# A change to a kernel

A Trainium2 kernel in Tile for eight cores. Each change is traced through the code before it is run; then its result is given, and at the end why.

## The inputs

From the reference program:

~~~python
kernel_name = 'mk_seq_postln_d1_jaxref_r4_0ec9a3'
~~~

The reference program's inputs, by name, type and shape, before any split over the cores:

~~~text
L0_attn_hidden_states: bfloat16 [4, 1024, 512]
L0_attn_Wq: bfloat16 [512, 512]
L0_attn_Wk: bfloat16 [512, 512]
L0_attn_Wv: bfloat16 [512, 512]
L0_attn_Wo: bfloat16 [512, 512]
L0_attn_learnable_bias: bfloat16 [32, 256]
L0_attn_softmax_offset: bfloat16 [32]
L0_ffn_weight: bfloat16 [512, 512]
L0_ffn_bias: bfloat16 [512]
~~~

## The kernel

This version passes the check below.

~~~python
import numpy as np
import ml_dtypes
import concourse.bass as bass
import concourse.tile as tile
from concourse import mybir
F32 = mybir.dt.float32
BF = mybir.dt.bfloat16
U32 = mybir.dt.uint32
ACT = mybir.ActivationFunctionType
ALU = mybir.AluOpType
AX = mybir.AxisListType
GROUPS = [list(range(8))]
S = 1024
D = 512
H = 16
HD = 16
NT = 4
S_BUFS, O_BUFS, M_BUFS, P_BUFS = 3, 1, 1, 8
def input_shard_spec():
    return {
        "L0_attn_hidden_states": (("core_a", "core_b"), None, None),
        "L0_attn_Wq": ("hbm", None),
        "L0_attn_Wk": ("hbm", None),
        "L0_attn_Wv": ("hbm", None),
        "L0_attn_learnable_bias": ("hbm", None),
        "L0_attn_softmax_offset": ("hbm",),
        "L0_ffn_weight": (("core_a", "core_b", "hbm"), None),
    }
def _tables():
    half = HD // 2
    inv = 1.0 / 10000.0 ** (np.arange(half, dtype=np.float32) / half)
    fr = np.outer(np.arange(S, dtype=np.float32), inv.astype(np.float32))
    c, s = np.cos(fr), np.sin(fr)
    p = np.arange(128) % HD
    cos = c[:, p % half].T
    sin = (np.where(p < half, -1.0, 1.0)[None, :] * s[:, p % half]).T
    cs = np.stack([cos, sin], axis=1)
    ident = np.eye(128)
    swap = np.zeros((128, 128))
    swap[np.arange(128), np.arange(128) ^ 8] = 1.0
    mats = np.stack([ident, ident[::-1], swap], axis=1)
    mask = np.zeros((128, 4, 128))
    mask[np.arange(128), np.arange(128) % 64 // HD, :] = 1.0
    f = lambda a: np.ascontiguousarray(a).astype(ml_dtypes.bfloat16)
    return f(cs), f(mats), f(mask)
class _Op:
    def __init__(self, eng, dur, fn, deps, prio, take, give, after, behind):
        self.behind = behind
        self.eng, self.dur, self.fn, self.deps, self.prio = eng, dur, fn, deps, prio
        self.take, self.give, self.after = take, give, after
        self.start = self.end = None
class _Plan:
    def __init__(self, tokens):
        self.ops = []
        self.tokens = {k: [0.0] * n for k, n in tokens.items()}
    def op(self, eng, dur, fn, deps=(), prio=0.0, take=None, give=None, after=0.0, behind=None):
        o = _Op(eng, dur, fn, [d for d in (*deps, behind) if d is not None], prio, take, give, after, behind)
        self.ops.append(o)
        return o
    def write(self):
        def lat(a, b):
            if a.eng is None:
                return 0.0
            if a.eng == b.eng:
                return 0.0 if a.eng == "PE" else 0.12
            return 0.25 if a.eng == "PE" else 0.18
        left, free = list(self.ops), {}
        while left:
            best = {}
            for o in left:
                if any(d.end is None for d in o.deps):
                    continue
                if o.take and not self.tokens[o.take]:
                    continue
                t = max([o.after, free.get(o.eng, 0.0)] + [d.end + lat(d, o) for d in o.deps if d is not o.behind])
                if o.take:
                    t = max(t, min(self.tokens[o.take]))
                best.setdefault(o.eng, []).append((t, o))
            assert best, "nothing can run"
            pick = None
            for eng, cand in best.items():
                m = min(t for t, _ in cand)
                t, o = min(((t, o) for t, o in cand if eng is None or t <= m + 0.2), key=lambda c: (c[1].prio, c[0]))
                if pick is None or t < pick[0]:
                    pick = (t, o)
            t, o = pick
            o.start, o.end = t, t + o.dur
            if o.eng is not None:
                free[o.eng] = o.end
            if o.take:
                self.tokens[o.take].remove(min(self.tokens[o.take]))
            if o.give:
                self.tokens[o.give].append(o.end + 0.1)
            left.remove(o)
        for o in sorted(self.ops, key=lambda o: o.start):
            if o.fn:
                o.fn()
def kernel(tc: tile.TileContext, ins: dict, outs: list) -> None:
    nc = tc.nc
    x = ins["L0_attn_hidden_states"]
    wq, wk, wv, wo = (ins["L0_attn_W" + c] for c in "qkvo")
    lb, off = ins["L0_attn_learnable_bias"], ins["L0_attn_softmax_offset"]
    wf, fb = ins["L0_ffn_weight"], ins["L0_ffn_bias"]
    out = outs[0]
    cs_np, mats_np, mask_np = _tables()
    cs_d = nc.inline_tensor(cs_np, name="rope_tab")
    mats_d = nc.inline_tensor(mats_np, name="mats_tab")
    mask_d = nc.inline_tensor(mask_np, name="mask_tab")
    pid = nc.partition_id()
    par = pid % 2
    bat = pid // 2
    from contextlib import ExitStack
    with ExitStack() as ctx, ExitStack() as body:
        cst = ctx.enter_context(tc.sbuf_pool(name="cst", bufs=1))
        wk2 = ctx.enter_context(tc.sbuf_pool(name="wk2", bufs=2))
        ppool = ctx.enter_context(tc.sbuf_pool(name="ppool", bufs=P_BUFS))
        qpool = ctx.enter_context(tc.sbuf_pool(name="qpool", bufs=4))
        ps_s = ctx.enter_context(tc.psum_pool(name="ps_s", bufs=S_BUFS))
        ps_o = ctx.enter_context(tc.psum_pool(name="ps_o", bufs=O_BUFS))
        ps_m = ctx.enter_context(tc.psum_pool(name="ps_m", bufs=M_BUFS))
        ROWL = 512
        epad = nc.dram_tensor("epad_d", [H, ROWL], BF)
        def ctile(shape, dt, name):
            return cst.tile(shape, dt, name=name)
        xr = x[0]
        lbt = ctile([H, 256], BF, "lbt")
        nc.scalar.dma_start(out=lbt[:], in_=lb[:, :])
        offb = ctile([128, H], BF, "offb")
        nc.scalar.dma_start(out=offb[:], in_=off[:].unsqueeze(0).to_broadcast([128, H]))
        wkT = ctile([128, 4, 256], BF, "wkT")
        wqT = ctile([128, 4, 256], BF, "wqT")
        wvT = ctile([128, 4, 256], BF, "wvT")
        woT = ctile([128, 4, 512], BF, "woT")
        xT = [ctile([128, 4, 256], BF, f"xT{t}") for t in range(NT)]
        cs = ctile([128, 2, S], BF, "cs")
        mats = ctile([128, 3, 128], BF, "mats")
        mask = ctile([128, 4, 128], BF, "mask")
        ident, flip, swap = mats[:, 0, :], mats[:, 1, :], mats[:, 2, :]
        nc.sync.dma_start_transpose(out=xT[0][:], in_=xr[0:256, :])
        nc.sync.dma_start_transpose(out=wkT[:], in_=wk[:, :])
        nc.scalar.dma_start(out=mats[:], in_=mats_d[:, :, :])
        nc.scalar.dma_start(out=cs[:, :, 0:256], in_=cs_d[:, :, 0:256])
        nc.sync.dma_start_transpose(out=wqT[:], in_=wq[:, :])
        nc.scalar.dma_start(out=mask[:], in_=mask_d[:, :, :])
        nc.sync.dma_start_transpose(out=wvT[:], in_=wv[:, :])
        mhalf = ctile([128, 1], F32, "mhalf")
        nc.vector.memset(mhalf[:], -0.5)
        dummy = ctile([128, 1], F32, "dummy")
        nc.scalar.activation(dummy[:], mhalf[:], ACT.Exp)
        warm = ctile([128, 512], BF, "warm")
        nc.gpsimd.memset(warm[:], 0.0)
        wps = ps_s.tile([128, 2, 512], F32, name="S")
        for i in range(9):
            nc.tensor.matmul(wps[:, i % 2, :], lhsT=warm[:, 0:128], rhs=warm[:], start=True, stop=True)
        ev = ctile([H, ROWL], BF, "ev")
        nc.vector.memset(ev[:, 0:128], 1.0)
        nc.vector.memset(ev[:, 384:ROWL], 0.0)
        nc.scalar.activation(ev[:, 128:384], lbt[:, ::-1], ACT.Exp)
        expoff = ctile([128, H], F32, "expoff")
        nc.scalar.activation(expoff[:], offb[:], ACT.Exp)
        one_if = ctile([128, 2], BF, "one_if")
        nc.vector.memset(one_if[:], 1.0)
        lbmax = ctile([H, 1], F32, "lbmax")
        nc.scalar.dma_start(out=epad[:, :], in_=ev[:])
        eb = ctile([128, H, 384], BF, "eb")
        for h0 in range(0, H, 8):
            base = epad[:, :]
            nc.scalar.dma_start(
                out=eb[:, h0 : h0 + 8, :],
                in_=bass.AP(tensor=base.tensor, offset=base.offset + h0 * ROWL,
                            ap=[[1, 128], [ROWL, 8], [1, 384]]),
            )
        nc.sync.dma_start_transpose(out=xT[1][:], in_=xr[256:512, :])
        nc.sync.dma_start(out=cs[:, :, 256:S], in_=cs_d[:, :, 256:S])
        for t in range(2, NT):
            nc.sync.dma_start_transpose(out=xT[t][:], in_=xr[256 * t : 256 * t + 256, :])
        nc.sync.dma_start_transpose(out=woT[:], in_=wo[:, :])
        wfr = ctile([64, 512], BF, "wfr")
        nc.sync.dma_start(out=wfr[:], in_=wf[:, :])
        fbias = ctile([128, 512], BF, "fbias")
        nc.sync.dma_start(out=fbias[:], in_=fb[:].unsqueeze(0).to_broadcast([128, 512]))
        xq = ctile([128, 3, 512], BF, "xq")
        for t in range(3):
            src = xr[256 * t : 256 * t + 256, :]
            nc.sync.dma_start(out=xq[:, t, :], in_=src[bass.ds(par * 128, 128), :])
        xh = ctile([128, 2, 256], BF, "xh")
        fbh = ctile([128, 256], BF, "fbh")
        for hf in range(2):
            cols = slice(256 * hf, 256 * hf + 256)
            nc.sync.dma_start(out=fbh[64 * hf : 64 * hf + 64, :], in_=fb[cols].unsqueeze(0).to_broadcast([64, 256]))
            for i in range(2):
                src = xr[128 * (6 + i) : 128 * (6 + i) + 128, cols]
                nc.sync.dma_start(out=xh[64 * hf : 64 * hf + 64, i, :], in_=src[bass.ds(par * 64, 64), :])
        E = mybir.EngineType
        wfT = ctile([128, 8, 4, 64], BF, "wfT")
        kT = [ctile([128, 2, 256], BF, f"kT{t}") for t in range(NT)]
        qm = {}
        V = [ctile([128, 2, H, 17], BF, f"V{t}") for t in range(NT)]
        for t in range(NT):
            nc.gpsimd.memset(V[t][:, :, :, 16:17], 1.0)
        den_all = ctile([128, 8, H], F32, "den_all")
        mine_a = [ctile([128, 2, 2, 128], BF, f"mine_a{t}") for t in range(NT)]
        every_o = [ctile([128, 8, 512], BF, f"every_o{t}") for t in range(3)] + [
            ctile([128, 8, 256], BF, f"every_o{n}") for n in (6, 7)]
        every_a = [ctile([128, 8, 512], BF, f"every_a{t}") for t in range(3)] + [
            ctile([128, 8, 256], BF, "every_a6"), ctile([128, 8, 258], BF, "every_a7")]
        mine_a7 = ctile([128, 258], BF, "mine_a7")
        unsafe = ctile([128, 2], F32, "unsafe")
        coll = []
        def open_collective():
            cc = body.enter_context(tc.collective(
                replica_groups=GROUPS, sems=11,
                shared_outs=[wfT[:]] + [e[:] for e in every_a + every_o]))
            coll.extend([cc, iter(cc.sems)])
        def gather(dst, src):
            cc, sems = coll
            sem = next(sems)
            inc = cc.remote_dma_broadcast_einops(dst, src, remote_sem=sem, repeat="R p f -> S p R f")
            cc.wait_inc(sem, inc, acquire=[dst])
        plan = _Plan({"S": S_BUFS, "P": P_BUFS, "O": O_BUFS, "M": M_BUFS, "Q": 4})
        op = plan.op
        box = {}
        def mm(ps, lhsT, rhs, start, stop):
            nc.tensor.matmul(ps, lhsT=lhsT, rhs=rhs, start=start, stop=stop)
        arrive = {"xT0": 5.6, "xT1": 9.5, "xT2": 14.0, "xT3": 16.0}
        k_op, v_op, q_op = [None] * NT, [None] * NT, [None] * 8
        def project_parts(t, key, w, wT, hold, prio, dep):
            part = lambda c: ps_of(key)[:, 256 * c : 256 * c + 256]
            def ps_of(key):
                return box[key]
            def first():
                if hold == "M":
                    box[key] = ps_m.tile([128, 512], F32, name="misc")[:]
                else:
                    box[key] = ps_s.tile([128, 2, 512], F32, name="S")[:, 0, :]
                half(0)
            def half(c):
                for k in range(4):
                    if w == "v":
                        mm(part(c), xT[t][:, k, 128 * c : 128 * c + 128], wT[:, k, :], k == 0, k == 3)
                    else:
                        mm(part(c), wT[:, k, 128 * c : 128 * c + 128], xT[t][:, k, :], k == 0, k == 3)
            d = 0.55
            a = op("PE", d, first, [dep], prio, take=hold, after=max(arrive[f"xT{t}"], {"k": 5.6, "q": 6.0, "v": 7.5}[w]))
            return op("PE", d, lambda: half(1), [a], prio)
        def evac_kb(key, dep, prio):
            def f():
                kb = box["kb" + key] = wk2.tile([128, 2, 256], BF, name="kb" + key[0])
                nc.scalar.copy(kb[:].rearrange("p c r -> p (c r)"), box[key])
            return op("ACT", 0.48, f, [dep], prio)
        def rotate(t, key, kb, prio, eng, give, dst):
            tab = lambda i: cs[:, i : i + 1, 256 * t : 256 * t + 256].to_broadcast([128, 2, 256])
            def swap_f():
                mm(box[key], swap, box["kb" + key][:].rearrange("p c r -> p (c r)"), True, True)
            def m1_f():
                m1 = box["m1" + key] = wk2.tile([128, 2, 256], BF, name="m1" + key[0])
                (nc.gpsimd if eng == "POOL" else nc.vector).tensor_tensor(
                    out=m1[:], in0=box["kb" + key][:], in1=tab(0), op=ALU.mult)
            def m2_f():
                m2 = box["m2" + key] = wk2.tile([128, 2, 256], BF, name="m2" + key[0])
                nc.vector.tensor_tensor(
                    out=m2[:], in0=box[key].rearrange("p (c r) -> p c r", c=2), in1=tab(1), op=ALU.mult)
            def add_f():
                nc.vector.tensor_tensor(out=dst(), in0=box["m1" + key][:], in1=box["m2" + key][:], op=ALU.add)
            sw = op("PE", 0.3, swap_f, [kb], prio)
            m1 = op(eng, 1.15 if eng == "POOL" else 0.34, m1_f, [kb], prio)
            m2 = op("DVE", 0.61, m2_f, [sw], prio, give=give)
            return op("DVE", 0.34, add_f, [m1, m2], prio)
        def mask_op(n, dep, prio, eng):
            def f():
                qm[n] = qpool.tile([128, 2, 4, 128], BF, name="qm")
                (nc.gpsimd if eng == "POOL" else nc.vector).tensor_tensor(
                    out=qm[n][:], in0=box[f"qr{n // 2}"][:, :, n % 2, ::-1].unsqueeze(2).to_broadcast([128, 2, 4, 128]),
                    in1=mask[:].unsqueeze(1).to_broadcast([128, 2, 4, 128]), op=ALU.mult)
            return op(eng, 2.25 if eng == "POOL" else 0.62, f, [dep], prio, take="Q")
        def q_dst(t):
            def f():
                box[f"qr{t}"] = wk2.tile([128, 2, 2, 128], BF, name="qr")
                return box[f"qr{t}"][:].rearrange("p c a r -> p c (a r)")
            return f
        def evac_v(t, key, dep, prio, eng, give):
            def f():
                src = box[key].rearrange("p (a h d) -> p a h d", a=2, d=16)
                if eng == "ACT":
                    nc.scalar.copy(V[t][:, :, :, 0:16], src)
                else:
                    nc.vector.tensor_copy(V[t][:, :, :, 0:16], src)
            return op(eng, 0.5 if eng == "ACT" else 0.6, f, [dep], prio, give=give)
        units = [(n, jb, ch) for n in range(8) for jb in range(n, -1, -1) for ch in range(2)]
        NU = len(units)
        first_slot = {n: next(i for i, u in enumerate(units) if u[0] == n) for n in range(8)}
        for t in range(NT):
            base = {0: -20.0, 1: -3.0}.get(t, first_slot[2 * t] - 14.0)
            engs = {0: ("DVE", "DVE", "DVE"), 1: ("POOL", "DVE", "POOL")}.get(t, ("POOL", "POOL", "POOL"))
            qh, kh = {0: ("S", "S"), 1: ("S", "M")}.get(t, ("M", "M"))
            q_ps = project_parts(t, f"q{t}", "q", wqT, qh, base, None)
            k_ps = project_parts(t, f"k{t}", "k", wkT, kh, base + 1, q_ps)
            q_kb = evac_kb(f"q{t}", q_ps, base)
            k_kb = evac_kb(f"k{t}", k_ps, base + 1)
            qq = rotate(t, f"q{t}", q_kb, base, engs[0], qh, q_dst(t))
            k_op[t] = rotate(t, f"k{t}", k_kb, base + 1, "POOL", kh, lambda t=t: kT[t][:])
            q_op[2 * t] = mask_op(2 * t, qq, base + 1.5, engs[1])
            q_op[2 * t + 1] = mask_op(2 * t + 1, qq, base + 3, engs[2])
            v_ps = project_parts(t, f"v{t}", "v", wvT, "M", base + 3, k_ps)
            v_op[t] = evac_v(t, f"v{t}", v_ps, base + 3, "ACT" if t < 2 else "DVE", "M")
        def qk_f(u):
            n, jb, ch = units[u]
            def f():
                st = box["S", u] = ps_s.tile([128, 2, 512], F32, name="S")
                for b in range(2):
                    mm(st[:, b, :], kT[jb // 2][64 * b : 64 * b + 64, ch, 128 * (jb % 2) : 128 * (jb % 2) + 128],
                       qm[n][64 * b : 64 * b + 64, ch].rearrange("p h r -> p (h r)"), True, True)
            return f
        def exp_f(u):
            def f():
                P = box["P", u] = ppool.tile([128, 8, 128], BF, name="P")
                nc.scalar.activation(
                    P[:].rearrange("p h r -> p (h r)"), box.pop(("S", u))[:].rearrange("p b c -> p (b c)"),
                    ACT.Exp, scale=0.25)
            return f
        def eb_f(u):
            n, jb, ch = units[u]
            c0 = 128 * (2 - (n - jb))
            def f():
                P = box["P", u]
                nc.vector.tensor_tensor(out=P[:], in0=P[:], in1=eb[:, 8 * ch : 8 * ch + 8, c0 : c0 + 128], op=ALU.mult)
            return f
        def pv_f(u):
            n, jb, ch = units[u]
            first, last = jb == n and ch == 0, jb == 0 and ch == 1
            def f():
                if first:
                    box["O", n] = ps_o.tile([128, H, 17], F32, name="O")
                P = box.pop(("P", u))
                for h in range(8):
                    mm(box["O", n][:, 8 * ch + h, :], P[:, h, :], V[jb // 2][:, jb % 2, 8 * ch + h, :],
                       first and h == 0, last and h == 7)
            return f
        def normalise_f(n):
            def f():
                O = box.pop(("O", n))
                dn = den_all[:, n, :]
                nc.vector.tensor_tensor(out=dn, in0=O[:, :, 16], in1=expoff[:], op=ALU.add)
                rc = wk2.tile([128, H], F32, name="rc")
                nc.vector.reciprocal(rc[:], dn)
                attn = box["attn", n] = wk2.tile([128, 256], BF, name="attn")
                nc.vector.tensor_tensor(
                    out=attn[:].rearrange("p (h d) -> p h d", d=16),
                    in0=O[:, :, 0:16], in1=rc[:].unsqueeze(2).to_broadcast([128, H, 16]), op=ALU.mult)
            return f
        def flip_f(n):
            def f():
                st = ps_s.tile([128, 2, 512], F32, name="S")
                pt = box["flip", n] = st[:, 0, 0:256].rearrange("p (c r) -> p c r", c=2)
                attn = box.pop(("attn", n))
                for k in range(2):
                    mm(pt[:, k, :], attn[:, 128 * k : 128 * k + 128], flip, True, True)
            return f
        def unflip_f(n):
            if n == 7:
                dst = mine_a7[:, 0:256].rearrange("p (c r) -> p c r", c=2)
            else:
                dst = mine_a[n // 2][:, n % 2]
            return lambda: nc.vector.tensor_copy(dst, box.pop(("flip", n)))
        def check_f(tiles, col):
            def f():
                dn = den_all[:, tiles, :].rearrange("p n h -> p (n h)")
                k = dn.shape[1]
                lo, hi = wk2.tile([128, k], F32, name=f"lo{col}"), wk2.tile([128, k], F32, name=f"hi{col}")
                nc.vector.tensor_scalar(out=lo[:], in0=dn, scalar1=1e-12, scalar2=None, op0=ALU.is_gt)
                nc.vector.scalar_tensor_tensor(out=hi[:], in0=dn, scalar=1e30, in1=lo[:], op0=ALU.is_lt, op1=ALU.mult)
                nc.vector.tensor_reduce(out=unsafe[:, col : col + 1], in_=hi[:], axis=AX.X, op=ALU.min)
                if col:
                    nc.vector.tensor_scalar(out=mine_a7[:, 256:258], in0=unsafe[:, 0:1].to_broadcast([128, 2]),
                                            scalar1=unsafe[:, 1:2], scalar2=None, op0=ALU.mult)
            return f
        qk_prev = exp_prev = pv_prev = None
        got_a, flips = {}, {}
        opened = op("POOL", 0.1, open_collective, [], 10.0, after=19.0)
        for u, (n, jb, ch) in enumerate(units):
            qk = qk_prev = op("PE", 0.45, qk_f(u), [k_op[jb // 2], q_op[n]], u - 2.0, take="S", behind=qk_prev,
                              give="Q" if u + 1 == NU or units[u + 1][0] != n else None)
            e = exp_prev = op("ACT", 0.905, exp_f(u), [qk], u, take="P", give="S", behind=exp_prev)
            if n - jb < 3:
                e = op("DVE", 0.61, eb_f(u), [e], u, after=12.0)
            first, last = jb == n and ch == 0, jb == 0 and ch == 1
            pv = pv_prev = op("PE", 0.33, pv_f(u), [pv_prev, e, v_op[jb // 2]], u + 0.5, take="O" if first else None, give="P")
            if last:
                hot = -100.0 if n == 7 else u - 2.0
                nrm = op("DVE", 0.9, normalise_f(n), [pv], hot, give="O")
                fl = op("PE", 0.3, flip_f(n), [nrm], hot, take="S")
                flips[n] = op("DVE", 0.34, unflip_f(n), [fl], hot, give="S")
                if n == 6:
                    checked = op("DVE", 0.5, check_f(slice(0, 7), 0), [nrm], hot + 6.0)
                if n == 7:
                    checked = op("DVE", 0.3, check_f(slice(7, 8), 1), [nrm, checked], hot - 1.0)
                if n >= 6:
                    src = mine_a7[:] if n == 7 else mine_a[3][:, 0].rearrange("p c r -> p (c r)")
                    send = op("POOL", 0.3, lambda n=n, src=src: gather(every_a[n - 3][:], src),
                              [flips[n], checked, opened], -50.0)
                    got_a[n] = op(None, 3.0, None, [send])
                elif n % 2:
                    t = n // 2
                    send = op("POOL", 0.3, lambda t=t: gather(every_a[t][:], mine_a[t][:].rearrange("p a c r -> p (a c r)")),
                              [flips[n - 1], flips[n], opened], -50.0)
                    got_a[t] = op(None, 4.7, None, [send])
        g32 = lambda ap: ap.rearrange("p (g k) -> p g k", k=32)
        def quant_ops(src, outt, P, w, dep, prio, fast, tag):
            C = 1.5 * 2.0**22
            G = w // 32
            b32 = lambda ap: ap.unsqueeze(2).to_broadcast([P, G, 32])
            def T(name, w_, dt=F32):
                if (tag, name) not in box:
                    box[tag, name] = wk2.tile([P, w_], dt, name=name)
                return box[tag, name]
            def bits(o, i):
                nc.vector.tensor_scalar(out=o[:].bitcast(U32), in0=i.bitcast(U32), scalar1=0x7F800000,
                                        scalar2=None, op0=ALU.bitwise_and)
            def amax():
                am = T("q_am", G)
                nc.vector.tensor_reduce(out=am[:], in_=g32(src()), axis=AX.X, op=ALU.max, apply_absolute_value=True)
                if fast:
                    bits(T("q_e", w), src())
                nc.vector.tensor_scalar_max(am[:], am[:], 1.1754943508222875e-38)
                bits(T("q_sc", G), am[:])
            if fast:
                def f2():
                    e, sc, s4 = T("q_e", w), T("q_sc", G), T("q_s4", G)
                    nc.vector.tensor_scalar_mul(s4[:], sc[:], 0.25 * C)
                    nc.vector.tensor_scalar_mul(T("q_hi", G)[:], sc[:], 1.5)
                    nc.vector.tensor_scalar_mul(T("q_lo", G)[:], sc[:], -1.5)
                    nc.vector.scalar_tensor_tensor(out=g32(e[:]), in0=g32(e[:]), scalar=C, in1=b32(s4[:]),
                                                   op0=ALU.mult, op1=ALU.max)
                def f4():
                    r, e = T("q_r", w), T("q_e", w)
                    nc.vector.tensor_tensor(out=r[:], in0=e[:], in1=src(), op=ALU.add)
                    nc.vector.tensor_tensor(out=r[:], in0=r[:], in1=e[:], op=ALU.subtract)
                    nc.vector.tensor_tensor(out=g32(r[:]), in0=g32(r[:]), in1=b32(T("q_hi", G)[:]), op=ALU.min)
                    nc.vector.tensor_tensor(out=g32(outt()), in0=g32(r[:]), in1=b32(T("q_lo", G)[:]), op=ALU.max)
                k = w / 512
                o = op("DVE", 0.45 + 0.95 * k, amax, [dep], prio)
                o = op("DVE", 0.45 + 0.6 * k, f2, [o], prio)
                return op("DVE", 0.4 + 2.5 * k, f4, [o], prio)
            def f1():
                amax()
                nc.vector.tensor_scalar(out=T("q_inv", G)[:].bitcast(U32), in0=T("q_sc", G)[:].bitcast(U32),
                                        scalar1=0x7F000000, scalar2=-1, op0=ALU.subtract, op1=ALU.mult)
            def f2():
                nc.gpsimd.tensor_tensor(out=g32(T("q_x", w)[:]), in0=g32(src()), in1=b32(T("q_inv", G)[:]), op=ALU.mult)
            def f3():
                e = T("q_e", w)
                bits(e, T("q_x", w)[:])
                nc.vector.tensor_scalar(out=e[:], in0=e[:], scalar1=0.25, scalar2=C, op0=ALU.max, op1=ALU.mult)
            def f4():
                x_, e = T("q_x", w), T("q_e", w)
                nc.gpsimd.tensor_tensor(out=x_[:], in0=x_[:], in1=e[:], op=ALU.add)
                nc.gpsimd.tensor_tensor(out=T("q_b", w, BF)[:], in0=x_[:], in1=e[:], op=ALU.subtract)
            def f5():
                nc.vector.tensor_scalar(out=T("q_b", w, BF)[:], in0=T("q_b", w, BF)[:], scalar1=1.5, scalar2=-1.5,
                                        op0=ALU.min, op1=ALU.max)
            def f6():
                nc.gpsimd.tensor_tensor(out=g32(outt()), in0=g32(T("q_b", w, BF)[:]), in1=b32(T("q_sc", G)[:]), op=ALU.mult)
            o = op("DVE", 1.2, f1, [dep], prio)
            o = op("POOL", 1.25, f2, [o], prio + 1)
            o = op("DVE", 0.8, f3, [o], prio + 2)
            o = op("POOL", 2.5, f4, [o], prio + 3)
            o = op("DVE", 0.21, f5, [o], prio + 4)
            return op("POOL", 1.25, f6, [o], prio + 4)
        wfT_m = ctile([128, 4, 64], BF, "wfT_m")
        def ffn_weight(prio):
            def f0():
                box["wff"] = wk2.tile([64, 512], F32, name="x1")
                nc.gpsimd.tensor_copy(box["wff"][:], wfr[:])
            def out():
                if "wfq" not in box:
                    box["wfq"] = wk2.tile([64, 512], BF, name="aq")
                return box["wfq"][:]
            def tr():
                pt = box["wfp"] = ps_m.tile([128, 4, 64], BF, name="misc")
                for k in range(4):
                    nc.tensor.transpose(pt[:, k, :], box["wfq"][:, 128 * k : 128 * k + 128], ident[0:64, 0:64])
            o = op("POOL", 0.6, f0, [], prio, after=20.0)
            o = quant_ops(lambda: box["wff"][:], out, 64, 512, o, prio, True, "w")
            o = op("PE", 0.3, tr, [o], prio, take="M")
            o = op("DVE", 0.25, lambda: nc.vector.tensor_copy(wfT_m[:], box["wfp"][:]), [o], prio, give="M")
            o = op("POOL", 0.3, lambda: gather(
                wfT[:].rearrange("p s k n -> p s (k n)"), wfT_m[:].rearrange("p k n -> p (k n)")), [o, opened], prio)
            return op(None, 4.7, None, [o])
        def norm_ops(key, y, dst, dep, prio, w, stats):
            def f1():
                stats()
                mv = box["mv", key] = wk2.tile([128, 2], F32, name="bmv")
                if w == 512:
                    st = wk2.tile([128, 6], F32, name="bst")
                    nc.vector.bn_stats(st[:], y()[:])
                else:
                    st = wk2.tile([128, 2, 6], F32, name="bst2")
                    nc.vector.bn_stats(st[:, 0, :], y()[:])
                    nc.vector.tensor_copy(st[0:64, 1, :], st[64:128, 0, :])
                    nc.vector.tensor_copy(st[64:128, 1, :], st[0:64, 0, :])
                nc.vector.bn_aggr(mv[:], st[:])
            def f2():
                mv = box["mv", key]
                ve = wk2.tile([128, 1], F32, name="ve")
                nc.gpsimd.tensor_scalar_add(ve[:], mv[:, 1:2], 1e-5)
                rs = box["rs", key] = wk2.tile([128, 1], F32, name="rs")
                nc.gpsimd.tensor_tensor(out=rs[:], in0=ve[:], in1=mhalf[:], op=ALU.pow)
            def f3():
                mv, rs = box["mv", key], box["rs", key]
                nc.vector.tensor_scalar(out=dst(), in0=y()[:], scalar1=mv[:, 0:1], scalar2=rs[:],
                                        op0=ALU.subtract, op1=ALU.mult)
            o = op("DVE", 1.55 if w == 512 else 1.25, f1, [dep], prio, give="M")
            o = op("POOL", 0.85, f2, [o], prio)
            return op("DVE", 0.46 if w == 512 else 0.3, f3, [o], prio)
        def post(t, n, prio, step):
            full = n is None
            w = 512 if full else 256
            slot = t if full else n - 3
            key = ("post", slot)
            def W(name, shape=None, dt=F32):
                if (key, name) not in box:
                    box[key, name] = wk2.tile(shape, dt, name=name)
                return box[key, name]
            def pick():
                at = W("attnT", [128, 4, 128 if full else 64], BF)
                if full:
                    nc.vector.tensor_copy(
                        at[:].rearrange("p (s c) r -> p s (c r)", s=2),
                        every_a[slot][:].rearrange("p s (a f) -> p (s a) f", a=2)[:, bass.ds(4 * bat + par, 2, 2), :])
                else:
                    nc.vector.tensor_copy(
                        at[:].rearrange("p (s c) r -> p s c r", s=2),
                        every_a[slot][:, :, 0:256].rearrange("p s (k r) -> p s k r", r=64)[:, bass.ds(2 * bat, 2), bass.ds(par, 2, 2), :])
            def wo_f():
                ps = box[key, "wo"] = ps_m.tile([128, w], F32, name="misc")
                for k in range(4):
                    if full:
                        mm(ps[:], W("attnT")[:, k, :], woT[:, k, :], k == 0, k == 3)
                    else:
                        for hf in range(2):
                            mm(ps[64 * hf : 64 * hf + 64, :], W("attnT")[:, k, :], woT[:, k, 256 * hf : 256 * hf + 256],
                               k == 0, k == 3)
            res = lambda: xq[:, t, :] if full else xh[:, n - 6, :]
            def y_f():
                nc.vector.tensor_tensor(out=W("y", [128, w])[:], in0=box[key, "wo"][:], in1=res(), op=ALU.add)
            def tr():
                pt = box[key, "aTp"] = ps_m.tile([128, w // 128, 128], BF, name="misc")
                for k in range(w // 128):
                    nc.tensor.transpose(pt[:, k, :], W("aq")[:, 128 * k : 128 * k + 128], ident)
            def ffn():
                ps = box[key, "ff"] = ps_m.tile([128, w], F32, name="misc")
                for k in range(4):
                    if full:
                        mm(ps[:], W("aT")[:, k, :], wfT[:, :, k, :], k == 0, k == 3)
                    else:
                        for hf in range(2):
                            mm(ps[64 * hf : 64 * hf + 64, :], W("aT")[:, k % 2, 64 * (k // 2) : 64 * (k // 2) + 64],
                               wfT[:, 4 * hf : 4 * hf + 4, k, :], k == 0, k == 3)
            def y2_f():
                nc.vector.tensor_tensor(out=W("y2", [128, w])[:], in0=box[key, "ff"][:], in1=W("z")[:], op=ALU.add)
            def store():
                if full:
                    for b in range(4):
                        dst = out[b, 256 * t : 256 * t + 256, :].rearrange("(s p) c -> p s c", s=2)
                        nc.sync.dma_start(out=dst, in_=every_o[slot][:, 2 * b : 2 * b + 2, :])
                else:
                    for s_ in range(2):
                        for hf in range(2):
                            dst = out[:, 128 * n + 64 * s_ : 128 * n + 64 * s_ + 64, 256 * hf : 256 * hf + 256]
                            eng = nc.scalar if n == 7 and hf else nc.sync
                            eng.dma_start(out=dst.rearrange("b r c -> r b c"),
                                          in_=every_o[slot][64 * hf : 64 * hf + 64, s_::2, :])
            p = lambda i: prio + i * step
            o = op("DVE", 0.25, pick, [got_a[t if full else n]], p(0))
            o = op("PE", 1.1, wo_f, [o], p(0.5), take="M")
            x1 = norm_ops((key, 1), lambda: W("y"), lambda: W("x1", [128, w])[:], o, p(1), w, y_f)
            z = op("POOL", 1.15 if full else 0.65, lambda: nc.gpsimd.tensor_tensor(
                out=W("z", [128, w])[:], in0=W("x1")[:], in1=(fbias if full else fbh)[:], op=ALU.add), [x1], p(6))
            q = quant_ops(lambda: W("x1")[:], lambda: W("aq", [128, w], BF)[:], 128, w, x1, p(2), not full, key)
            o = op("PE", 0.5, tr, [q], p(7), take="M")
            o = op("DVE", 0.34 if full else 0.2, lambda: nc.vector.tensor_copy(
                W("aT", [128, w // 128, 128], BF)[:], box[key, "aTp"][:]), [o], p(7), give="M")
            o = op("PE", 1.1, ffn, [o, wf_in], p(8), take="M")
            m = norm_ops((key, 2), lambda: W("y2"), lambda: W("mine", [128, w], BF)[:], op(None, 0.0, None, [o, z]), p(9), w, y2_f)
            o = op("POOL", 0.3, lambda: gather(every_o[slot][:], W("mine")[:]), [m], -50.0)
            op(None, 0.0, store, [op(None, 4.5 if full else 3.0, None, [o])])
        wf_in = ffn_weight(22.0)
        post(0, None, first_slot[5] - 8.0, 1.0)
        post(1, None, first_slot[6] + 4.0, 1.0)
        post(2, None, first_slot[7] + 0.0, 1.0)
        post(3, 6, first_slot[7] + 14.0, 1.0)
        post(3, 7, -90.0, 0.1)
        n_bad = ctile([1, 1], mybir.dt.int32, "n_bad")
        def agree():
            worst = wk2.tile([128, 1], BF, name="worst")
            nc.vector.tensor_reduce(out=worst[:], in_=every_a[4][:, :, 256], axis=AX.X, op=ALU.min)
            bad = wk2.tile([128, 1], BF, name="bad")
            nc.vector.tensor_scalar(out=bad[:], in0=worst[:], scalar1=-1.0, scalar2=1.0, op0=ALU.mult, op1=ALU.add)
            box["bad"] = bad
        def count():
            ps = box["n_bad"] = ps_s.tile([128, 2, 512], F32, name="S")[0:1, 0, 0:1]
            mm(ps, box["bad"][:], one_if[:, 0:1], True, True)
        o = op("DVE", 0.2, agree, [got_a[7]], -10.0)
        o = op("PE", 0.1, count, [o], -10.0, take="S")
        o = op("DVE", 0.1, lambda: nc.vector.tensor_copy(n_bad[:], box["n_bad"]), [o], -10.0, give="S")
        with tc.manual_schedule(engines={E.PE, E.DVE, E.Activation, E.Pool}):
            plan.write()
        body.close()
        redo = nc.values_load(n_bad[0:1, 0:1], min_val=0, max_val=128)
        with tc.If(redo > 0):
            nc.sync.dma_start(out=lbt[:], in_=lb[:, :])
~~~

## The check

Each version is built for the chip and then run in the instruction-level simulator with its race detector on. The run must end, and the outputs must be finite and agree with the reference within bounds. A version can fail by a data race, a semaphore race, a deadlock, NaN or inf, wrong values, a read of memory that it has not written, or a refusal by the build. The simulator fills memory that was never written with NaN and refuses most reads of bytes that still belong to an earlier tile. Tile gives a tile its slot at its first write; tiles of one tag take their slots in the order in which the code first writes them, while other ready work may be reordered; a deadlock over slots is found when the kernel is built.

## Change 1, to the kernel above

~~~diff
--- before.py
+++ after.py
@@ -158,9 +158,12 @@
         nc.scalar.activation(ev[:, 128:384], lbt[:, ::-1], ACT.Exp)
         expoff = ctile([128, H], F32, "expoff")
         nc.scalar.activation(expoff[:], offb[:], ACT.Exp)
-        one_if = ctile([128, 2], BF, "one_if")
+        offb32 = ctile([128, H], F32, "offb32")
+        nc.gpsimd.tensor_copy(offb32[:], offb[:])
+        one_if = ctile([128, 128], BF, "one_if")
         nc.vector.memset(one_if[:], 1.0)
         lbmax = ctile([H, 1], F32, "lbmax")
+        lb_ok = ctile([H, 1], BF, "lb_ok")
         nc.scalar.dma_start(out=epad[:, :], in_=ev[:])
         eb = ctile([128, H, 384], BF, "eb")
         for h0 in range(0, H, 8):
@@ -205,7 +208,7 @@
         every_a = [ctile([128, 8, 512], BF, f"every_a{t}") for t in range(3)] + [
             ctile([128, 8, 256], BF, "every_a6"), ctile([128, 8, 258], BF, "every_a7")]
         mine_a7 = ctile([128, 258], BF, "mine_a7")
-        unsafe = ctile([128, 2], F32, "unsafe")
+        safe = ctile([128, 2], F32, "safe")
         coll = []
         def open_collective():
             cc = body.enter_context(tc.collective(
@@ -340,7 +343,7 @@
             def f():
                 O = box.pop(("O", n))
                 dn = den_all[:, n, :]
-                nc.vector.tensor_tensor(out=dn, in0=O[:, :, 16], in1=expoff[:], op=ALU.add)
+                nc.vector.tensor_tensor(out=dn, in0=O[:, :, 16], in1=box.get("expoff", expoff)[:], op=ALU.add)
                 rc = wk2.tile([128, H], F32, name="rc")
                 nc.vector.reciprocal(rc[:], dn)
                 attn = box["attn", n] = wk2.tile([128, 256], BF, name="attn")
@@ -362,6 +365,16 @@
             else:
                 dst = mine_a[n // 2][:, n % 2]
             return lambda: nc.vector.tensor_copy(dst, box.pop(("flip", n)))
+        def bias_f():
+            nc.vector.tensor_reduce(out=lbmax[:], in_=lbt[:], axis=AX.X, op=ALU.max, apply_absolute_value=True)
+            nc.vector.tensor_scalar(out=lb_ok[:], in0=lbmax[:], scalar1=40.0, scalar2=None, op0=ALU.is_le)
+        def bias_sum_f():
+            box["lb_ok_ps"] = ps_m.tile([128, 1], F32, name="misc")[:]
+            mm(box["lb_ok_ps"], one_if[0:H, :], lb_ok[:], True, True)
+        def bias_ok_f():
+            ok = wk2.tile([128, 1], F32, name="ok")
+            nc.vector.tensor_copy(ok[:], box["lb_ok_ps"])
+            box["lb_ok"] = ok[:]
         def check_f(tiles, col):
             def f():
                 dn = den_all[:, tiles, :].rearrange("p n h -> p (n h)")
@@ -369,10 +382,13 @@
                 lo, hi = wk2.tile([128, k], F32, name=f"lo{col}"), wk2.tile([128, k], F32, name=f"hi{col}")
                 nc.vector.tensor_scalar(out=lo[:], in0=dn, scalar1=1e-12, scalar2=None, op0=ALU.is_gt)
                 nc.vector.scalar_tensor_tensor(out=hi[:], in0=dn, scalar=1e30, in1=lo[:], op0=ALU.is_lt, op1=ALU.mult)
-                nc.vector.tensor_reduce(out=unsafe[:, col : col + 1], in_=hi[:], axis=AX.X, op=ALU.min)
-                if col:
-                    nc.vector.tensor_scalar(out=mine_a7[:, 256:258], in0=unsafe[:, 0:1].to_broadcast([128, 2]),
-                                            scalar1=unsafe[:, 1:2], scalar2=None, op0=ALU.mult)
+                nc.vector.tensor_reduce(out=safe[:, col : col + 1], in_=hi[:], axis=AX.X, op=ALU.min)
+                if not col:
+                    nc.vector.scalar_tensor_tensor(out=safe[:, 0:1], in0=box["lb_ok"], scalar=H - 0.5, in1=safe[:, 0:1],
+                                                   op0=ALU.is_gt, op1=ALU.mult)
+                else:
+                    nc.vector.tensor_scalar(out=mine_a7[:, 256:258], in0=safe[:, 0:1].to_broadcast([128, 2]),
+                                            scalar1=safe[:, 1:2], scalar2=None, op0=ALU.mult)
             return f
         qk_prev = exp_prev = pv_prev = None
         got_a, flips = {}, {}
@@ -391,7 +407,10 @@
                 fl = op("PE", 0.3, flip_f(n), [nrm], hot, take="S")
                 flips[n] = op("DVE", 0.34, unflip_f(n), [fl], hot, give="S")
                 if n == 6:
-                    checked = op("DVE", 0.5, check_f(slice(0, 7), 0), [nrm], hot + 6.0)
+                    lb_checked = op("DVE", 0.5, bias_f, [], 30.0, after=25.0)
+                    lb_checked = op("PE", 0.1, bias_sum_f, [lb_checked], 30.0, take="M")
+                    lb_checked = op("DVE", 0.1, bias_ok_f, [lb_checked], 30.0, give="M")
+                    checked = op("DVE", 0.5, check_f(slice(0, 7), 0), [nrm, lb_checked], hot + 6.0)
                 if n == 7:
                     checked = op("DVE", 0.3, check_f(slice(7, 8), 1), [nrm, checked], hot - 1.0)
                 if n >= 6:
@@ -590,6 +609,71 @@
         post(2, None, first_slot[7] + 0.0, 1.0)
         post(3, 6, first_slot[7] + 14.0, 1.0)
         post(3, 7, -90.0, 0.1)
+        def safe_attention():
+            box.clear()
+            coll.clear()
+            raw = ev
+            nc.vector.memset(raw[:, 0:128], 0.0)
+            nc.vector.memset(raw[:, 384:ROWL], -3.0e38)
+            nc.vector.tensor_copy(raw[:, 128:384], lbt[:, ::-1])
+            epad2 = nc.dram_tensor("epad2_d", [H, ROWL], BF)
+            nc.scalar.dma_start(out=epad2[:, :], in_=raw[:])
+            at = epad2[:, :]
+            nc.scalar.dma_start(out=eb[:], in_=bass.AP(tensor=at.tensor, offset=at.offset, ap=[[1, 128], [ROWL, H], [1, 384]]))
+            eom = box["expoff"] = wk2.tile([128, H], F32, name="eom")
+            for n in range(8):
+                t = n // 2
+                L = 128 * (n + 1)
+                if n % 2 == 0:
+                    key = f"q{t}"
+                    ps = box[key] = ps_m.tile([128, 512], F32, name="misc")[:]
+                    for c in range(2):
+                        for k in range(4):
+                            mm(ps[:, 256 * c : 256 * c + 256], wqT[:, k, 128 * c : 128 * c + 128], xT[t][:, k, :],
+                               k == 0, k == 3)
+                    kb = wk2.tile([128, 2, 256], BF, name="kbq")
+                    nc.scalar.copy(kb[:].rearrange("p c r -> p (c r)"), ps)
+                    mm(ps, swap, kb[:].rearrange("p c r -> p (c r)"), True, True)
+                    m1, m2 = wk2.tile([128, 2, 256], BF, name="m1q"), wk2.tile([128, 2, 256], BF, name="m2q")
+                    tab = lambda i: cs[:, i : i + 1, 256 * t : 256 * t + 256].to_broadcast([128, 2, 256])
+                    nc.vector.tensor_tensor(out=m1[:], in0=kb[:], in1=tab(0), op=ALU.mult)
+                    nc.vector.tensor_tensor(out=m2[:], in0=ps.rearrange("p (c r) -> p c r", c=2), in1=tab(1), op=ALU.mult)
+                    nc.vector.tensor_tensor(out=q_dst(t)(), in0=m1[:], in1=m2[:], op=ALU.add)
+                q = qpool.tile([128, 2, 4, 128], BF, name="qm")
+                nc.vector.tensor_tensor(
+                    out=q[:], in0=box[f"qr{t}"][:, :, n % 2, ::-1].unsqueeze(2).to_broadcast([128, 2, 4, 128]),
+                    in1=mask[:].unsqueeze(1).to_broadcast([128, 2, 4, 128]), op=ALU.mult)
+                O = box["O", n] = ps_o.tile([128, H, 17], F32, name="O")
+                for h in range(H):
+                    ch, b, hh = h // 8, h % 8 // 4, h % 4
+                    st = ps_s.tile([128, 2, 512], F32, name="S")[:].rearrange("p b c -> p (b c)")
+                    for j in range(0, L, 256):
+                        w = min(256, L - j)
+                        mm(st[:, j : j + w], q[64 * b : 64 * b + 64, ch, hh, :], kT[j // 256][64 * b : 64 * b + 64, ch, 0:w],
+                           True, True)
+                    sc = st
+                    nc.scalar.mul(sc[:, 0:L], st[:, 0:L], 0.25)
+                    near = min(L, 384)
+                    nc.vector.tensor_tensor(out=sc[:, L - near : L], in0=sc[:, L - near : L], in1=eb[:, h, 384 - near : 384],
+                                            op=ALU.add)
+                    mx = wk2.tile([128, 1], F32, name="mx")
+                    nc.vector.tensor_reduce(out=mx[:], in_=sc[:, 0:L], axis=AX.X, op=ALU.max)
+                    neg = wk2.tile([128, 1], F32, name="neg")
+                    nc.vector.tensor_scalar(out=neg[:], in0=mx[:], scalar1=offb32[:, h : h + 1], scalar2=-1.0,
+                                            op0=ALU.max, op1=ALU.mult)
+                    P = (wkT, wvT)[h % 2][:].rearrange("p k c -> p (k c)")
+                    nc.scalar.activation(P[:, 0:L], sc[:, 0:L], ACT.Exp, bias=neg[:])
+                    nc.scalar.activation(eom[:, h : h + 1], offb32[:, h : h + 1], ACT.Exp, bias=neg[:])
+                    pt = ps_m.tile([128, 8, 128], BF, name="misc")
+                    for jb in range(n + 1):
+                        nc.tensor.transpose(pt[:, jb, :], P[:, 128 * jb : 128 * jb + 128], ident)
+                    PT = ppool.tile([128, 8, 128], BF, name="P")
+                    nc.vector.tensor_copy(PT[:, 0 : n + 1, :], pt[:, 0 : n + 1, :])
+                    for jb in range(n + 1):
+                        mm(O[:, h, :], PT[:, jb, :], V[jb // 2][:, jb % 2, h, :], h == 0 and jb == 0, h == H - 1 and jb == n)
+                normalise_f(n)()
+                flip_f(n)()
+                unflip_f(n)()
         n_bad = ctile([1, 1], mybir.dt.int32, "n_bad")
         def agree():
             worst = wk2.tile([128, 1], BF, name="worst")
@@ -608,4 +692,18 @@
         body.close()
         redo = nc.values_load(n_bad[0:1, 0:1], min_val=0, max_val=128)
         with tc.If(redo > 0):
-            nc.sync.dma_start(out=lbt[:], in_=lb[:, :])
+            with tc.manual_schedule(engines={E.PE, E.DVE, E.Activation, E.Pool}):
+                safe_attention()
+                plan = _Plan({"S": S_BUFS, "P": P_BUFS, "O": O_BUFS, "M": M_BUFS, "Q": 4})
+                op = plan.op
+                opened = op("POOL", 0.1, open_collective, [])
+                wf_in, got_a = None, {}
+                for t in range(5):
+                    src = (mine_a7[:] if t == 4 else mine_a[3][:, 0].rearrange("p c r -> p (c r)") if t == 3 else
+                           mine_a[t][:].rearrange("p a c r -> p (a c r)"))
+                    send = op("POOL", 0.3, lambda t=t, src=src: gather(every_a[t][:], src), [opened], -50.0)
+                    got_a[t if t < 3 else t + 3] = op(None, 4.7, None, [send])
+                for t in range(5):
+                    post(min(t, 3), None if t < 3 else t + 3, 0.0, 1.0)
+                plan.write()
+            body.close()
~~~

### Trace

1. The diff, in order.
   - New constant tiles `offb32` (F32 [128,16]) and `lb_ok` (BF [16,1]). `one_if` widens from 2 to 128 columns.
   - `unsafe` is renamed `safe`.
   - `normalise_f` reads `box.get("expoff", expoff)`.
   - `bias_f`, `bias_sum_f` and `bias_ok_f` are new. They use one "misc" PSUM tile and a wk2 tile `ok`.
   - `check_f` multiplies the bias verdict into `safe[:, 0:1]`.
   - The plan gains three ops, with M taken and given.
   - `safe_attention` is new. It touches `ev`, a DRAM tensor, `eb`, `wkT`, `wvT` and the tags qm, S, O, misc and P.
   - The `tc.If` body now holds that function, a second plan, a second collective, five gathers and five `post` calls.

2. Bias check.
   - `lbt` is written by the first scalar DMA. `bias_f` reads it into `lbmax`, then `lb_ok`, on 16 partitions.
   - The matmul `mm(box["lb_ok_ps"], one_if[0:H, :], lb_ok[:], True, True)` contracts K=16 with M=128 and N=1, so each partition gets 16 when all heads pass.
   - `scalar=H - 0.5` tests 16 > 15.5 and yields 1. The update of `safe[:, 0:1]` reads and writes the same elements one for one.
   - `count` still uses `one_if[:, 0:1]`, which memset covers. Every new name is written before it is read.

3. Does the new M user unbalance the first plan? `bias_sum_f` takes M and `bias_ok_f` gives it back after reading the tile. `bias_ok_f` needs only that matmul, so the token returns, and the emission is sorted by start. This closes.

4. SBUF space, bytes per partition, with 32-byte padding.
   - Old cst comes to 129,888, of which every_a and every_o are 65,568 and `eb` 12,288.
   - ppool is 8 × 2048 = 16,384 and qpool 4 × 2048 = 8,192.
   - One wk2 set:
     - kb, m1 and m2 for q and k 6144, qr 1024, rc 64, attn 512
     - lo and hi 1024
     - the six group-wide quantiser tiles 384, q_e, q_r and q_x 6144, q_b 1024
     - x1 2048, aq 1024, statistics 192
     - attnT 1024, y, z and y2 6144, aT 1024, mine 1024, worst and bad 64
   - That set is 28,864, or 57,728 for two. The old total is 212,192.
   - Growth: offb32 64, one_if 224, lb_ok 32, and twice (eom 64 + mx 32 + neg 32 + ok 32) = 320. That is 640 in all.
   - The new total is 212,832, against 208 KiB = 212,992, the usable size the Trainium skill gives on its SBUF page as approximate. It fits only narrowly on this count.

5. PSUM. ps_s is 3 × 2 banks, ps_o one, ps_m one: 8 in all, unchanged. The new `pt` of [128,8,128] BF is 2048 bytes, exactly one bank.

6. `safe_attention` by hand.
   - n=0, L=128: one matmul of w=128, near=128, bias columns 256..383.
   - n=3, L=512: two matmuls of 256, near=384, all bias columns.
   - n=7, L=1024: four matmuls, two per bank, and 8 transposes into `pt`.
   - The bias index is r + 384 - L + j with r = 127 - i, which is 383 - d for distance d. This is the index the main path uses. Negative d lands at 384 and above, where `raw` holds -3.0e38.
   - `tensor_tensor` on `sc` has one PSUM and one SBUF input, and writes fp32, which the skill's PSUM page allows.
   - `eom` takes the place of `expoff` in the denominator. Rows stay reversed until `flip_f`, as in the main path.

7. Slots inside `safe_attention`. The code is in plain order. "misc" holds `ps` until m2 has read it, then each `pt` until the copy to `PT`. Each earlier tile's last reader is issued before the next tile's first write, so this part closes.

8. Names in the second plan.
   - `op`, `wf_in`, `got_a` and `opened` are rebound in `kernel`, and `post` reads them as closure variables.
   - `wf_in = None` is filtered by `if d is not None`.
   - got_a has keys 0, 1, 2, 6 and 7, which `post` looks up.
   - Ten gathers use ten of 11 semaphores. `coll.clear()` runs before the collective is reopened.

9. Can the five posts share wk2 (2 slots per tag) and M (1 slot)? All are called with prio 0.0 and step 1.0. The plan holds tokens for S, P, O, M and Q, but none for wk2 tags such as `attnT`. Working out `write()`:
   - opened ends at 0.1. The sends start at 0.22, 0.52, 0.82, 1.12 and 1.42, each lasting 0.3.
   - With 0.18 latency and 4.7 duration, got_a ends at 5.40, 5.70, 6.00, 6.30 and 6.60.
   - The picks on DVE (0.25 each) start at those five times.
   - `wo_f` of post 0 starts on PE at 5.65 + 0.18 = 5.83, takes the only M and ends at 6.93.
   - f1 of post 0, which runs `y_f` and gives M, can start at 6.93 + 0.25 = 7.18.
   - Until then DVE has no other candidate, so the emitted DVE order is pick 0, 1, 2, 3, 4, f1(0).

10. Slots under that order. Each pick writes `W("attnT", ...)`, a new wk2 tile of one tag with two slots.
    - Pick 0 and pick 1 take the two slots.
    - Pick 2 needs tile 0 released by `wo_f`(0), which can run: "misc" is free and pick 0 is done.
    - Pick 3 needs tile 1 released by `wo_f`(1).
    - `wo_f`(1) writes `ps_m.tile(..., name="misc")`, a pool with one buffer. It needs the misc tile of post 0 released, whose reader is `y_f`(0): `in0=box[key, "wo"][:]` on DVE.
    - `y_f`(0) stands behind pick 3 and pick 4 on DVE.
    - The cycle is pick 3 → `wo_f`(1) → `y_f`(0) → pick 3.

11. Could the scheduler run `y_f`(0) ahead of pick 3? The block is `tc.manual_schedule(engines={E.PE, E.DVE, E.Activation, E.Pool})`, which names DVE. The plan's emission order is what that block exists to keep, so DVE follows the code. The inside of `manual_schedule` is not printed; that is the one reservation. In the first plan the posts are spread over the units by `first_slot` and by the arrival of their gathers, so four picks do not pile up before the first `y_f`.

12. Does an untaken branch hide this? `redo` is probably 0, but the instructions under `tc.If` are scheduled and given slots at build time. A slot cycle is therefore met whatever the data.

13. Weighing. The first-pass changes hold and space fits narrowly. The fallback arithmetic also holds by index. The slot cycle in the fallback's five equal-priority posts follows from fixed plan numbers, so it is the same on every build. Opening a collective inside `tc.If` and the narrow space margin are lesser risks, both refusals. The forecast is a deadlock over the `attnT` and "misc" slots, found when the kernel is built.

Verdict before the run: it deadlocks (chance of passing: 15 in 100).

### Result

The version deadlocked.

~~~text
concourse.bass_interp.DeadlockException: Deadlock detected!
Tile misc_5155 (needed by I-5156, InstMatmult from kernel.py::227) is waiting for a slot of tag 'misc' (without tag= or offset=, a tile's tag is its name) of pool 'ps_m' (bufs=1); all of that tag's slots are held by misc_5138.
Tile attnT_5145 (needed by I-5146, InstTensorCopy from kernel.py::550) is waiting for a slot of tag 'attnT' (without tag= or offset=, a tile's tag is its name) of pool 'wk2' (bufs=2); all of that tag's slots are held by attnT_5136, attnT_5143.
If the tiles on a line above must be live at the same time, raise bufs= for their tag or give some of them another tag.
Core 0, ins I-5148, InstTensorCopy from kernel.py::550 deadlocked waiting for instruction I-5146, InstTensorCopy from kernel.py::550 to start in instruction I-5148
Core 0, ins I-5150, InstTensorTensor from kernel.py::564 deadlocked waiting for instruction I-5148, InstTensorCopy from kernel.py::550 to start in instruction I-5150
Core 0, ins I-5153, InstBNStats from kernel.py::514 deadlocked waiting for instruction I-5150, InstTensorTensor from kernel.py::564 to complete in instruction I-5153
Core 0, ins I-5154, InstBNStatsAggregate from kernel.py::520 deadlocked waiting for instruction I-5153, InstBNStats from kernel.py::514 to complete in instruction I-5154
Core 0, ins I-5157, InstMatmult from kernel.py::227 deadlocked waiting for instruction I-5156, InstMatmult from kernel.py::227 to start in instruction I-5157
Core 0, ins I-5158, InstMatmult from kernel.py::227 deadlocked waiting for instruction I-5157, InstMatmult from kernel.py::227 to start in instruction I-5158
Core 0, ins I-5161, InstTensorScalarPtr from kernel.py::524 deadlocked waiting for instruction I-5154, InstBNStatsAggregate from kernel.py::520 to complete in instruction I-5161
Core 0, ins I-5163, InstTensorTensor from kernel.py::526 deadlocked waiting for instruction I-5161, InstTensorScalarPtr from kernel.py::524 to complete in instruction I-5163
[cut]
~~~

## Why change 1 failed

Another version passed the same check. Against the failing version:

~~~diff
--- before.py
+++ after.py
@@ -694,16 +694,14 @@
         with tc.If(redo > 0):
             with tc.manual_schedule(engines={E.PE, E.DVE, E.Activation, E.Pool}):
                 safe_attention()
-                plan = _Plan({"S": S_BUFS, "P": P_BUFS, "O": O_BUFS, "M": M_BUFS, "Q": 4})
-                op = plan.op
-                opened = op("POOL", 0.1, open_collective, [])
-                wf_in, got_a = None, {}
+                open_collective()
                 for t in range(5):
-                    src = (mine_a7[:] if t == 4 else mine_a[3][:, 0].rearrange("p c r -> p (c r)") if t == 3 else
+                    gather(every_a[t][:], mine_a7[:] if t == 4 else mine_a[3][:, 0].rearrange("p c r -> p (c r)") if t == 3 else
                            mine_a[t][:].rearrange("p a c r -> p (a c r)"))
-                    send = op("POOL", 0.3, lambda t=t, src=src: gather(every_a[t][:], src), [opened], -50.0)
-                    got_a[t if t < 3 else t + 3] = op(None, 4.7, None, [send])
+                wf_in, got_a = None, dict.fromkeys((0, 1, 2, 6, 7))
                 for t in range(5):
+                    plan = _Plan({"S": S_BUFS, "M": M_BUFS})
+                    op = plan.op
                     post(min(t, 3), None if t < 3 else t + 3, 0.0, 1.0)
-                plan.write()
+                    plan.write()
             body.close()
~~~

The second plan emits the picks of all five posts on DVE before the first `y_f`, but `attnT` has two slots (`wk2`, `bufs=2`) and "misc" has one (`ps_m`).

`opened` ends at 0.1, so the gathers arrive at 5.40, 5.70, 6.00, 6.30 and 6.60, and each pick starts at once. `wo_f` of post 0 runs 5.83 to 6.93, so `y_f` of post 0 starts no earlier than 7.18, after the fifth pick. `_Plan` counts M but has no token for `attnT`.

By that order the ids read as follows (likely; the message prints only some):
- `attnT_5136` is pick 1 and `attnT_5143` is pick 2.
- I-5146 is pick 3, waiting for a slot.
- I-5148 is pick 4.
- I-5150 is `y_f` of post 0.

Pick 3 waits for pick 1's tile, which `wo_f` of post 1 would release. That matmul, I-5156, waits for "misc", held by `misc_5138`. Its reader I-5150 waits for I-5148, which waits for I-5146.

The deciding rule, from the code and the message, is that DVE keeps the emitted order while slots are finite. The repair builds one `_Plan` per post and calls `plan.write()` inside the loop, so post 0's chain is written before pick 1. This cures the cycle.

On a chip. The build stops while the instructions are being ordered, so no program exists and nothing reaches a chip.

The trace in hindsight. The forecast was right, and by the real cause. Steps 9 and 10 decided it: the times, which a recount confirms, put five picks before f1(0), and that order and the cycle pick 3, `wo_f`(1), `y_f`(0) agree with the message.

Step 8 is false in "`opened` are rebound in `kernel`, and `post` reads them": `post` reads `op`, `wf_in` and `got_a`, while `opened` is read by the sends.

Step 11 rested on the unprinted inside of `manual_schedule`. The message settles it, since I-5150 waits for I-5148 to start.

The two lesser risks of step 13 are in the passing version too: it opens the collective inside `tc.If` and keeps the same tiles, and it builds.

To carry over. When several copies of a staged chain are put into one fixed-order plan at equal priority, find the op that frees the scarcest tag (here `y_f` of post 0, for "misc") and count the first stages that stand before it on its engine. Compare that with `bufs` of every tag they write plus the releases that can happen without that op, including tags for which the planner has no token: here five picks stand against two slots and one release.
